# A change to a kernel

A Trainium2 kernel in raw Bass. Each change is traced through the code before it is run; then its result is given, and at the end why.

## The inputs

From the reference program:

~~~python
kernel_name = 'mk_prb_d1_jaxref_r8_6d6c79'
~~~

The reference program's inputs, by name, type and shape:

~~~text
L0_attn_x: float32 [4, 1024, 128]
L0_attn_in_proj_w: float32 [256, 128]
L0_attn_in_proj_b: float32 [256]
L0_attn_conv_w: float32 [128, 1, 4]
L0_attn_conv_b: float32 [128]
L0_attn_x_proj_w: float32 [96, 128]
L0_attn_x_proj_b: float32 [96]
L0_attn_dt_proj_w: float32 [128, 64]
L0_attn_dt_proj_b: float32 [128]
L0_attn_A_log: float32 [1, 16]
L0_attn_D_param: float32 [128]
L0_attn_out_proj_w: float32 [128, 128]
L0_attn_out_proj_b: float32 [128]
L0_attn_skip_proj_w: float32 [128, 128]
L0_attn_skip_proj_b: float32 [128]
L0_ffn_rms_w: float32 [128]
L0_ffn_gate_w: float32 [8, 128]
L0_ffn_W1: float32 [8, 128, 512]
L0_ffn_b1: float32 [8, 512]
L0_ffn_W2: float32 [8, 512, 128]
L0_ffn_b2: float32 [8, 128]
~~~

## The kernel

This version passes the check below. Parts that the changes do not touch are left out, as marked.

~~~python
from contextlib import ExitStack
import concourse.bass as bass
from concourse import mybir
F32 = mybir.dt.float32
BF16 = mybir.dt.bfloat16
I32 = mybir.dt.int32
ALU = mybir.AluOpType
ACT = mybir.ActivationFunctionType
AX_X = mybir.AxisListType.X
P = 128
B, T, D = 4, 1024, 128
N = 16
K = 4
R = 64
E, F = 8, 512
L = 512
HALVES = T // L
CH = B * HALVES
BPC = L // P
NB = CH * BPC
EC = P // N
UNITS = D // EC
UB = UNITS * HALVES
QUADS = 4
FC = F // P
TILES = NB + E - 1
TPB = TILES // (B - 1)
# ... lines 28 to 33 stand in the diff
HEAD = 4
assert HEAD <= UNITS
DVE_P = {15, 31, 14, 30}
DVE_P_LAST = {15, 31, 14, 30, 5, 7, 9, 11, 13, 17, 19, 21, 23, 25, 27, 29}
# ... lines 38 to 59 left out
def block_program(nc, x, w_in, w_x, w_dt, w_out, w_skip, w_gate, w_exp, b1b2, cols, out_b2,
# ... lines 61 to 64 left out
    with ExitStack() as ctx:
        def sb(name, shape, dt=F32):
            return ctx.enter_context(nc.sbuf_tensor(name, shape, dt))
        def sem(name):
            return ctx.enter_context(nc.semaphore(name))
        acc = sb("acc", [P, NB, D])
        dd = sb("dd", [P, CH, 2, L])
        xc = sb("xc", [P, CH, L])
        sres = sb("sres", [P, CH, L])
        hst = sb("hst", [P, UNITS, L])
        xr = hst[:, UNITS // 2:UNITS, :].rearrange("p u (j d) -> p (u j) d", d=D)
        dbu = sb("dbu", [P, RING_B, L])
        ch_ = sb("ch", [P, RING_P, L])
        brep = sb("brep", [P, HALVES, L])
        crep = sb("crep", [P, HALVES, L])
        parts = sb("parts", [P, 3, 2 * L], BF16)
        rest = sb("rest", [P, 2 * L])
        stack = sb("stack", [P, HALVES, 4, 2, L], BF16)
        y1 = sb("y1", [P, L])
        yg = sb("yg", [P, L])
        wst = sb("wst", [P, 2, 2 * F])
        bst = sb("bst", [3, 2, F + D], BF16)
        xs = sb("xs", [P, 2, D])
        xsT = sb("xsT", [P, P])
        th = sb("th", [P, F])
        hid = sb("hid", [P, 2, F])
# ... lines 91 to 101 stand in the diff
        ones = sb("ones", [P, P])
        sel = sb("sel", [P, P], BF16)
        red = sb("red", [P, 4, 32])
        win = sb("win", [P, 2 * D])
        wx = sb("wx", [P, R + 2 * P])
        wdt = sb("wdt", [R, D])
        wout = sb("wout", [P, D])
        wskip = sb("wskip", [P, D])
        wgate = sb("wgate", [P, E])
# ... lines 111 to 116 stand in the diff
        bbp = crep[0:E, :, :].bitcast(BF16).rearrange("p h t -> p (h t)")[:, 0:3 * (F + D)].rearrange("p (k f) -> p k f", k=3)
        stats = sb("stats", [P, NB, 6])
        mv = sb("mv", [P, NB, 2])
        sm = sb("sm", [P, 12, NB])
        rt = hst[:, 2:5, :].rearrange("p u l -> p (u l)").rearrange("p (k e j) -> p k e j", k=6, e=E)
        first = sb("first", [P, E, NB])
# ... lines 123 to 129 stand in the diff
        score = sb("score", [P, NB])
        zero = th
        bank = [ctx.enter_context(nc.psum_tensor(f"bank{i}", [P, 512], F32)) for i in range(8)]
        bank_d, bank_u, bank_y, bank_h, bank_m, bank_f = bank[0:2], bank[2:4], bank[4], bank[5], bank[6], bank[7]
        rows_in = nc.dram_tensor("rows_in", [TILES * P, D], F32, kind="Internal").ap()
        rows_out = nc.dram_tensor("rows_out", [TILES * P, D], F32, kind="Internal").ap()
        bias_parts = nc.dram_tensor("bias_parts", [E, 3, F + D], BF16, kind="Internal").ap()
        part_rows = nc.dram_tensor("part_rows", [D, 3, 2, L], BF16, kind="Internal").ap()
# ... lines 138 to 143 stand in the diff
        tile_x_in = [sem(f"tile_x_in{i}") for i in range(2)]
        tile_w1_in = [sem(f"tile_w1_in{i}") for i in range(2)]
        tile_w2_in = [sem(f"tile_w2_in{i}") for i in range(2)]
# ... lines 147 to 151 left out
        const_made = sem("const_made")
        zero_made = sem("zero_made")
        sel_made = sem("sel_made")
        expa_made = sem("expa_made")
        nega_made = sem("nega_made")
        gatew_made = sem("gatew_made")
        aggregated = sem("aggregated")
# ... lines 159 to 166 stand in the diff
        xt_copied = sem("xt_copied")
        skip_made = sem("skip_made")
        gate_made = sem("gate_made")
        skip_added = sem("skip_added")
        inx_made = sem("inx_made")
        inres_made = sem("inres_made")
        xin_copied = sem("xin_copied")
        tap_made = sem("tap_made")
        conv_step = sem("conv_step")
        pad_made = sem("pad_made")
        xc_made = sem("xc_made")
        sres_made = sem("sres_made")
# ... lines 179 to 184 stand in the diff
        delta_made = sem("delta_made")
        du_made = sem("du_made")
        route = sem("route")
        rexp_made = sem("rexp_made")
        rank_made = sem("rank_made")
        routed = sem("routed")
        bsplit = sem("bsplit")
# ... lines 192 to 203 left out
        hi_made = sem("hi_made")
        rest_made = sem("rest_made")
        mid_made = sem("mid_made")
        lo_made = sem("lo_made")
# ... lines 208 to 213 left out
        hidden = sem("hidden")
        tanh_made = sem("tanh_made")
        gated = sem("gated")
# ... lines 217 to 224 stand in the diff
        BANKS, GROUPS, SLOTS = 2, 2, 2
        CREDITS = [(scanned, BANKS), (mulb, BANKS), (reduced, GROUPS), (down, SLOTS), (hidden, SLOTS), (xs_turned, SLOTS),
                   (gated, 1), (acc_added, 1),
                   (y1_made, 1), (ys_copied, 1), (pool_p, NP), (dve_p, ND), (ys_stored[0], 16), (ys_stored[1], 16)]
        def dd_of(c):
            if isinstance(c, int):
                return dd[:, c, :, :].rearrange("p w t -> p (w t)")
            return dd[:, bass.ds(c, 1), :, :].rearrange("p a w t -> p (a w t)")
# ... lines 233 to 236 left out
        def blocks_of(c):
            if isinstance(c, int):
                return acc[:, BPC * c:BPC * c + BPC, :]
            return acc[:, bass.ds(c * BPC, BPC), :]
        block = ctx.enter_context(nc.Block())
        @block.sync
        def _(sp):
            for credited, n in CREDITS:
                sp.sem_inc(credited, n)
# ... lines 246 to 254 stand in the diff
                    continue
                sp.dma_start(dst[tuple(slice(None) for _ in dst.shape)], src).then_inc(consts_in, 16)
            sp.wait_ge(zero_made, 1)
            sp.dma_start(rows_in[0:TILES // 3 * P, :].rearrange("(n p) d -> p n d", p=P),
                         zero[:, 0:P].unsqueeze(1).broadcast_to([P, TILES // 3, P])).then_inc(rows_zeroed, 16)
            sp.dma_start(rows_in[TILES // 3 * P:2 * TILES // 3 * P, :].rearrange("(n p) d -> p n d", p=P),
                         zero[:, 0:P].unsqueeze(1).broadcast_to([P, TILES // 3, P])).then_inc(rows_zeroed, 16)
            sp.dma_start(rows_in[2 * TILES // 3 * P:, :].rearrange("(n p) d -> p n d", p=P),
                         zero[:, 0:P].unsqueeze(1).broadcast_to([P, TILES // 3, P])).then_inc(rows_zeroed, 16)
            sp.wait_ge(bsplit, 6)
            sp.dma_start(bias_parts, bbp[:, :, :]).then_inc(bias_stored, 16)
            def store_parts(c):
                sp.wait_ge(lo_made, c + 1)
                if not (isinstance(c, int) and c == 0):
                    sp.wait_ge(repd, UNITS * (c - 1) + 1)
                    sp.wait_ge(repu, UNITS * (c - 1) + 1)
                sp.dma_start(part_rows.rearrange("d k w t -> d (k w t)"),
                             parts[:, :, :].rearrange("p k t -> p (k t)")).then_inc(parts_stored, 16)
            def load_stack(c, h):
                sp.wait_ge(parts_stored, 16 * (c + 1))
# ... lines 275 to 280 left out
            sp.wait_ge(bias_stored, 16)
            sp.wait_ge(scattered, 16 * NB)
            sp.wait_ge(routed, 2)
            weights, biases = {}, {}
            def load_rows(b, i):
                t, s = b * TPB + i, i % 2
                sp.wait_ge(xs_turned, t + (1 if i else 2))
                sp.dma_start(xs[:, s, :], rows_in[bass.ds(t * P, P), :]).then_inc(tile_x_in[s], 16)
            def load_w1(b, i):
# ... lines 290 to 293 left out
                sp.wait_ge(hidden, t + (1 if i else 2))
                sp.dma_start(wst[:, s, 0:F], weights[i][:, 0:F]).then_inc(tile_w1_in[s], 16)
                sp.dma_start(bst[:, s, 0:F], biases[i][:, 0:F]).then_inc(tile_w1_in[s], 16)
            def load_w2(b, i):
                t, s = b * TPB + i, i % 2
                sp.wait_ge(down, t + (1 if i else 2))
                sp.dma_start(wst[:, s, F:], weights[i][:, F:]).then_inc(tile_w2_in[s], 16)
                sp.dma_start(bst[:, s, F:], biases[i][:, F:]).then_inc(tile_w2_in[s], 16)
            def store_rows(b, i):
                t, s = b * TPB + i, i % 2
                sp.wait_ge(ys_copied, t + 1 + 1)
                sp.dma_start(rows_out[bass.ds(t * P, P), :], ysb[:, s, :]).then_inc(ys_stored[s], 16)
# ... lines 306 to 328 left out
            for c in range(CH):
                sp.wait_ge(combined, BPC * (c + 1))
                if c == CH - 1:
                    sp.wait_ge(acc_added, CH + 1)
                sp.dma_start(out_blocks[:, BPC * c:BPC * c + BPC, :], acc[:, BPC * c:BPC * c + BPC, :]).then_inc(out_stored, 16)
            sp.wait_ge(out_stored, 16 * CH)
        @block.gpsimd
        def _(pool):
# ... lines 337 to 348 stand in the diff
            for j in range(NB):
                pool.indirect_dma_start(out=rows_in[:, :], out_offset=bass.IndirectOffsetOnAxis(ap=posi[:, j:j + 1], axis=0),
                                        in_=xr[:, j, :], in_offset=None).then_inc(scattered, 16)
            def split_rest(c):
                pool.wait_ge(hi_made, c + 1)
                pool.tensor_tensor(rest[:, :], dd_of(c), parts[:, 0, :], ALU.subtract).then_inc(rest_made, 1)
# ... lines 355 to 363 stand in the diff
                more = not (last and h == HALVES - 1)
                if u == SLOT_REST and more:
                    split_rest(c + 1)
                if u == SLOT_LO and more:
                    split_lo(c + 1)
                if w in (pool_last if last else pool_units):
# ... lines 370 to 372 left out
                    pool.tensor_tensor(ch_[:, u % RING_P, :], hst[:, u, :], crep[:, h, :], ALU.mult).then_inc(pool_p, 1)
# ... lines 374 to 380 left out
                        pool.indirect_dma_start(out=gat[:, j % GAT, :], out_offset=None, in_=rows_out[:, :],
                                                in_offset=bass.IndirectOffsetOnAxis(ap=posi[:, j:j + 1], axis=0)
                                                ).then_inc(gathered[j % GAT], 16)
# ... lines 384 to 438 stand in the diff
            def split_mid(c):
                act.wait_ge(rest_made, c + 1)
                act.activation(parts[:, 1, :], rest[:, :], ACT.Copy).then_inc(mid_made, 1)
            def brep_copy(c, h):
                act.wait_ge(brep_mm, c + 1)
                if not (isinstance(c, int) and c == 0):
                    act.wait_ge(mulb, UNITS * (c - 1) + 1 + BANKS)
                act.activation(brep[:, h, :], bank_f[:, :], ACT.Identity, bias=col[:, 6:7]).then_inc(brep_ready, 1)
            def crep_copy(c, h):
                act.wait_ge(crep_mm, c + 1)
                if not (isinstance(c, int) and c == 0):
                    act.wait_ge(reduced, 4 * (c - 1) + GROUPS)
                act.activation(crep[:, h, :], bank_f[:, :], ACT.Identity, bias=col[:, 7:8]).then_inc(crep_ready, 1)
# ... lines 452 to 463 stand in the diff
                act.wait_ge(xs_turned, b * TPB + i + 1 + SLOTS)
                act.activation(xsT[:, :], bank_m[:, 0:P], ACT.Copy, scale=rms).then_inc(xs_copied, 1)
            def half_tanh(b, i):
# ... lines 467 to 469 left out
                act.activation(th[:, :], bank_h[:, :], ACT.Tanh, scale=0.5).then_inc(tanh_made, 1)
            def copy_rows(b, i):
# ... lines 472 to 474 left out
                act.activation(ysb[:, s, :], bank_m[:, P:2 * P], ACT.Copy).then_inc(ys_copied, 1)
            def slot(b, w, first_one, last):
# ... lines 477 to 498 left out
                if more and u == SLOT_B:
                    brep_copy(c + 1, hn)
# ... lines 501 to 504 left out
        def _(dve):
            steps = [0]
            def stat(ins):
                steps[0] += 1
# ... lines 509 to 562 stand in the diff
                    dve.tensor_copy(xin[1][:, 0:K - 1], xin[0][:, L:L + K - 1]).then_inc(pad_made, 1)
                    dve.wait_ge(pad_made, 2 + c // 2)
                dve.wait_ge(tap_made, c + 1)
                for n, k in enumerate(range(K - 2, -1, -1)):
                    if n:
# ... lines 568 to 579 stand in the diff
                done[0] += 1
                ins.then_inc(route, 1)
                dve.wait_ge(route, done[0])
            def per_token(v):
                return v.unsqueeze(1).broadcast_to([P, E, NB])
            def by_token(v):
                return v.rearrange("p e j -> p j e")
            dve.wait_ge(gate_made, CH)
# ... lines 588 to 593 stand in the diff
            step(dve.tensor_scalar(score[:, :], score[:, :], 0.5, None, ALU.mult))
            step(dve.scalar_tensor_tensor(out=rt[:, 2], in0=rt[:, 0], scalar=0.0, in1=first[:, :, :],
                                          op0=ALU.is_equal, op1=ALU.mult))
            step(dve.tensor_reduce(sm[:, 10, :], by_token(rt[:, 2]), AX_X, ALU.max))
# ... lines 598 to 606 stand in the diff
            step(dve.tensor_scalar(cnti[:, :], cnti[:, :], 7, 7, ALU.logical_shift_right, ALU.logical_shift_left))
            step(dve.tensor_copy(cnt[:, 1, :], cnti[:, :]))
            step(dve.tensor_tensor_scan(cnt[:, 2, :], ones[:, 0:E], cnt[:, 1, :], 0.0, ALU.mult, ALU.add))
            step(dve.tensor_tensor(cnt[:, 3, :], cnt[:, 2, :], cnt[:, 1, :], ALU.subtract))
            step(dve.tensor_tensor(rt[:, 5], within, rt[:, 4], ALU.add))
            step(dve.tensor_tensor(rt[:, 5], rt[:, 5], total, ALU.subtract))
            step(dve.tensor_tensor(rt[:, 5], rt[:, 5], cnt[:, 3, :].unsqueeze(2).broadcast_to([P, E, NB]), ALU.add))
            step(dve.tensor_tensor(rt[:, 5], rt[:, 5], rt[:, 3], ALU.mult))
            step(dve.tensor_reduce(sm[:, 10, :], by_token(rt[:, 5]), AX_X, ALU.add))
            dve.tensor_copy(posi[:, :], sm[:, 10, :]).then_inc(routed, 1)
# ... lines 617 to 639 stand in the diff
                dve.wait_ge(brep_ready, b * HALVES + h + 1)
                dve.tensor_tensor(dbu[:, w % RING_B, :], bank_u[w % 2][:, :], brep[:, h, :], ALU.mult).then_inc(mulb, 1)
            def scan(b, w, last):
# ... lines 643 to 652 left out
                if w == UNITS // 2:
                    dve.wait_ge(scattered, 16 * NB)
                start = hst[:, u, L - 1:L] if h else 0.0
                dve.tensor_tensor_scan(hst[:, u, :], bank_d[w % 2][:, :], dbu[:, w % RING_B, :], start,
                                       ALU.mult, ALU.add).then_inc(scanned, 1)
            drive(0, 0)
            drive(0, 1)
            def combine(j):
                dve.wait_ge(gathered[j % GAT], 16 * (j // GAT + 1))
                dve.scalar_tensor_tensor(out=acc[:, j, :], in0=gat[:, j % GAT, :], scalar=score[:, j:j + 1],
                                         in1=acc[:, j, :], op0=ALU.mult, op1=ALU.add).then_inc(combined, 1)
            def add_skip(c):
                dve.wait_ge(reduced, 4 * (c + 1) + GROUPS)
                dve.scalar_tensor_tensor(out=y1[:, :], in0=row_of(xc, c), scalar=col[:, 4:5], in1=bank_y[:, :],
                                         op0=ALU.mult, op1=ALU.add).then_inc(y1_made, 1)
            def gate_sum(c):
                dve.wait_ge(y1_made, c + 1 + 1)
                dve.wait_ge(proj_made, c)
                dve.tensor_tensor(yg[:, :], y1[:, :], row_of(sres, c), ALU.mult).then_inc(yg_made, 1)
            def add_projection(c):
                dve.wait_ge(proj_made, c + 1)
                dve.tensor_tensor(blocks_of(c), blocks_of(c), bank_f[:, :].rearrange("p (j d) -> p j d", d=D),
                                  ALU.add).then_inc(acc_added, 1)
            def slot(b, w, first_one, last):
# ... lines 677 to 689 left out
                if w in (DVE_P_LAST if last else DVE_P):
# ... lines 691 to 693 left out
                    dve.tensor_tensor(ch_[:, u % RING_P, :], hst[:, u, :], crep[:, h, :], ALU.mult).then_inc(dve_p, 1)
                if not last:
                    for i in range(TPB):
                        if w == slot_gate(i):
# ... lines 698 to 700 left out
                            dve.scalar_tensor_tensor(out=hid[:, i % 2, :], in0=th[:, :], scalar=1.0, in1=bank_h[:, :],
                                                     op0=ALU.add, op1=ALU.mult).then_inc(gated, 1)
# ... lines 703 to 710 left out
            add_skip(CH - 1)
            gate_sum(CH - 1)
            dve.wait_ge(combined, NB)
            add_projection(CH - 1)
        @block.tensor
        def _(pe):
            def turn(c):
                pe.wait_ge(xn_made, BPC * (c + 1))
# ... lines 719 to 737 stand in the diff
                if c >= 1:
                    pe.wait_ge(sres_made, c)
                pe.matmul(bank[6][:, :], win[:, D:2 * D], xt, start=True, stop=True).then_inc(inres_made, 1)
# ... lines 741 to 771 stand in the diff
                    pe.wait_ge(low_copied, CH)
                else:
                    pe.wait_ge(acc_added, c - 1 + 1)
                pe.matmul(bank_f[:, :], wx[:, R:R + P], row_of(xc, c), start=True, stop=True).then_inc(brep_mm, 1)
            def crep_matmul(c):
                pe.wait_ge(brep_ready, c + 1)
                pe.matmul(bank_f[:, :], wx[:, R + P:R + 2 * P], row_of(xc, c), start=True, stop=True).then_inc(crep_mm, 1)
            def rep_u(b, w):
# ... lines 780 to 785 left out
                pe.matmul(bank_u[w % 2][:, :], sel[rows, :], stack[rows, h, m, 1, :], start=True, stop=True,
                          tile_position=(32 * q, 0)).then_inc(repu, 1)
            def rep_d(b, w):
                h, u = divmod(w, UNITS)
                m, q = divmod(u, QUADS)
                pe.wait_ge(scanned, b * UB + w - 1 + BANKS)
                rows = slice(32 * q, 32 * q + 3 * EC)
                pe.matmul(bank_d[w % 2][:, :], sel[rows, :], stack[rows, h, m, 0, :], start=True, stop=True,
# ... lines 794 to 801 stand in the diff
                rep_d(0, w)
            rep_u(0, AHEAD)
            def reduce(b, h, m, last):
# ... lines 805 to 811 left out
                for q in range(QUADS):
                    mm = pe.matmul(bank_y[32 * q:32 * q + 32, :], red[:, m, :], ch_[:, (4 * m + q) % RING_P, :],
                                   start=(m == 0), stop=(m == 3), tile_position=(0, 32 * q))
                mm.then_inc(reduced, 1)
            def project(c):
                pe.wait_ge(yg_made, c + 1)
                pe.wait_ge(crep_ready, c + 2 if not isinstance(c, int) or c < CH - 1 else CH)
                for j in range(BPC):
                    mm = pe.matmul(bank_f[:, P * j:P * j + P], yg[:, P * j:P * j + P], wout[:, :], start=True, stop=True)
                mm.then_inc(proj_made, 1)
            def turn_rows(b, i):
# ... lines 823 to 825 left out
                pe.transpose(bank_m[:, 0:P], xs[:, s, :], ident[:, :]).then_inc(xs_turned, 1)
            def make_hidden(b, i):
# ... lines 828 to 831 left out
                for f in range(FC):
                    o = bank_h[:, P * f:P * f + P]
                    pe.matmul(o, bst[:, s, P * f:P * f + P], onesb[:, :], start=True, stop=False)
                    mm = pe.matmul(o, wst[:, s, P * f:P * f + P], xsT[:, :], start=False, stop=True)
                mm.then_inc(hidden, 1)
            def make_down(b, i):
# ... lines 838 to 843 left out
                for f in range(FC):
                    mm = pe.matmul(bank_m[:, P:2 * P], hid[:, s, P * f:P * f + P],
                                   wst[:, s, F + D * f:F + D * f + D], start=False, stop=(f == FC - 1))
                mm.then_inc(down, 1)
# ... lines 848 to 884 left out
def kernel(**inputs):
# ... lines 886 to 893 left out
    cols = np.stack([at("in_proj_b")[:D], at("in_proj_b")[D:], at("conv_b"), at("dt_proj_b"), at("D_param"),
# ... lines 895 to 899 left out
    sel = np.zeros((P, P), np.float32)
# ... lines 901 to 925 left out
~~~

## The check

Each version is built for the chip and then run in the instruction-level simulator with its race detector on. The run must end, and the outputs must be finite and agree with the reference within bounds. A version can fail by a data race, a semaphore race, a deadlock, NaN or inf, wrong values, a read of memory that it has not written, or a refusal by the build. The simulator fills memory that was never written with NaN and refuses most reads of bytes that still belong to an earlier tile. The race detector takes semaphore waits and drains, with what follows from them, as order. Queue order serves between TensorE's matmuls and transposes, except in the row-tile case below; on another engine it does not order a compute instruction's write after an earlier compute instruction's read, whatever the distance. It also counts as data races, when nothing orders them, two engines on one PSUM bank and 32-partition quadrant, reads included; two matmuls from different row tiles of one tiling mode into one bank and quadrant; and two Pool instructions in which different Q7 cores both read or both write the same 16 partitions, the cores being counted from each operand's start partition. A wait on an engine's compute instruction covers its earlier compute instructions. Most reads of SBUF or PSUM bytes last written under another tensor's name are refused, padding included.

## Change 1, to the kernel above

~~~diff
--- before.py
+++ after.py
@@ -28,6 +28,7 @@
 assert TPB * (B - 1) == TILES
 LN_EPS, RMS_EPS = 1e-5, 1e-6
 SOFTPLUS_CUT = 30.0
+ROOT_MAGIC = float(0x5F3759DF)
 RING_B, RING_P = 4, 8
 GAT = 4
 AHEAD = 2
@@ -91,11 +92,9 @@
         ysb = sb("ysb", [P, 2, D])
         xin = [dbu[:, 0:2, :].rearrange("p a l -> p (a l)")[:, 0:L + K - 1],
                dbu[:, 2:4, :].rearrange("p a l -> p (a l)")[:, 0:L + K - 1]]
+        xn = xr
         conv = [ch_[:, i, :] for i in range(2)]
         low = [ch_[0:R, 2 + i, :] for i in range(2)]
-        soft_z = [ch_[:, 4 + i, :] for i in range(2)]
-        soft_l = [ch_[:, 6 + i, :] for i in range(2)]
-        xn = [hst[:, i, :].rearrange("p (j d) -> p j d", d=D) for i in range(2)]
         gat = sb("gat", [P, GAT, D])
         ident = sb("ident", [P, P])
         strict = sb("strict", [P, P])
@@ -111,6 +110,7 @@
         col = sb("col", [P, 10 + K])
         lowb, rms, cw = col[0:R, 8:9], col[:, 9:10], col[:, 10:10 + K]
         ob = sb("ob", [2, D])
+        bias_rep = sb("bias_rep", [P, D])
         nega = sb("nega", [P, 2])
         onesb = sb("onesb", [3, P], BF16)
         bb = wst[0:E, :, :].rearrange("p s f -> p (s f)")[:, 0:3 * (F + D)].rearrange("p (k f) -> p k f", k=3)
@@ -123,7 +123,7 @@
         cnt = sb("cnt", [P, 6, E])
         cnti = sb("cnti", [P, E], I32)
         posi = sb("posi", [P, NB], I32)
-        tilec = sb("tilec", [1, TILES, E])
+        tilec = yg[0:1, 0:TILES * E].rearrange("p (t e) -> p t e", e=E)
         tcmp = y1[0:1, 0:TILES * E].rearrange("p (t e) -> p t e", e=E)
         tef = sb("tef", [1, TILES])
         tei = sb("tei", [1, TILES], I32)
@@ -138,6 +138,7 @@
         x_in = [sem(f"x_in{c}") for c in range(CH)]
         consts_in = sem("consts_in")
         gate_in = sem("gate_in")
+        proj_in = sem("proj_in")
         rows_zeroed = sem("rows_zeroed")
         bias_stored = sem("bias_stored")
         scattered = sem("scattered")
@@ -159,8 +160,10 @@
         score_made = sem("score_made")
         stat_made = sem("stat_made")
         small = sem("small")
-        ln_made = sem("ln_made")
-        rs_ready = sem("rs_ready")
+        rms_ready = sem("rms_ready")
+        bias_mm = sem("bias_mm")
+        bias_ready = sem("bias_ready")
+        bias_added = sem("bias_added")
         xn_made = sem("xn_made")
         xr_made = sem("xr_made")
         xt_turned = sem("xt_turned")
@@ -179,6 +182,7 @@
         low_made = sem("low_made")
         low_copied = sem("low_copied")
         dt_made = sem("dt_made")
+        x_made = sem("x_made")
         z_made = sem("z_made")
         e_made = sem("e_made")
         l_made = sem("l_made")
@@ -217,8 +221,9 @@
         down = sem("down")
         ys_copied = sem("ys_copied")
         combined = sem("combined")
-        CONSTS = [(win, w_in), (wx, w_x), (wdt, w_dt), (wout, w_out), (wskip, w_skip), (col, cols),
-                  (ob, out_b2), (strict, strict_in), (sel, None),
+        GATE_CONSTS = [(ident, ident_in), (wgate, w_gate), (col, cols)]
+        PROJ_CONSTS = [(win, w_in), (wskip, w_skip), (ob, out_b2)]
+        CONSTS = [(bb[:, 0, :], b1b2), (wx, w_x), (wdt, w_dt), (wout, w_out), (strict, strict_in), (sel, None),
                   (red, red_in), (first, first_in), (tilec, tile_in)]
         x_blocks = x.rearrange("b (n p) d -> p (b n) d", p=P)
         out_blocks = out.rearrange("b (n p) d -> p (b n) d", p=P)
@@ -246,9 +251,10 @@
             for c in range(CH):
                 sp.dma_start(acc[:, BPC * c:BPC * c + BPC, :], x_blocks[:, BPC * c:BPC * c + BPC, :]).then_inc(x_in[c], 16)
                 if c == 1:
-                    sp.dma_start(ident[:, :], ident_in).then_inc(gate_in, 16)
-                    sp.dma_start(wgate[:, :], w_gate).then_inc(gate_in, 16)
-                    sp.dma_start(bb[:, 0, :], b1b2).then_inc(gate_in, 16)
+                    for dst, src in GATE_CONSTS:
+                        sp.dma_start(dst[tuple(slice(None) for _ in dst.shape)], src).then_inc(gate_in, 16)
+                    for dst, src in PROJ_CONSTS:
+                        sp.dma_start(dst[tuple(slice(None) for _ in dst.shape)], src).then_inc(proj_in, 16)
             for dst, src in CONSTS:
                 if src is None:
                     sp.dma_start(rest[:, 0:P], sel_in).then_inc(consts_in, 16)
@@ -337,12 +343,27 @@
             pool.memset(zero[:, :], 0.0).then_inc(zero_made, 1)
             pool.memset(ones[:, :], 1.0).then_inc(const_made, 1)
             pool.memset(onesb[:, :], 1.0).then_inc(const_made, 1)
+            pool.wait_ge(bias_ready, 1)
             for c in range(CH):
-                pool.wait_ge(small, 12)
                 pool.wait_ge(xn_made, BPC * (c + 1))
-                pool.tensor_tensor(xr[:, BPC * c:BPC * c + BPC, :], xn[c % 2],
+                pool.tensor_tensor(blocks_of(c), blocks_of(c), bias_rep[:, :].unsqueeze(1).broadcast_to([P, BPC, D]),
+                                   ALU.add).then_inc(bias_added, 1)
+            pool.wait_ge(rms_ready, 1)
+            for c in range(CH):
+                pool.wait_ge(xt_turned, c + 1)
+                pool.tensor_tensor(xr[:, BPC * c:BPC * c + BPC, :], xr[:, BPC * c:BPC * c + BPC, :],
                                    sm[:, 9, BPC * c:BPC * c + BPC].unsqueeze(2).broadcast_to([P, BPC, D]),
                                    ALU.mult).then_inc(xr_made, 1)
+            def bias(n, ins):
+                ins.then_inc(bsplit, 1)
+                pool.wait_ge(bsplit, n)
+            pool.wait_ge(consts_in, 16 * len(CONSTS))
+            bias(1, pool.tensor_scalar(bb[:, 0, F:], bb[:, 0, F:], 2.0, None, ALU.mult))
+            bias(2, pool.tensor_copy(bbp[:, 0, :], bb[:, 0, :]))
+            bias(3, pool.tensor_tensor(bb[:, 1, :], bb[:, 0, :], bbp[:, 0, :], ALU.subtract))
+            bias(4, pool.tensor_copy(bbp[:, 1, :], bb[:, 1, :]))
+            bias(5, pool.tensor_tensor(bb[:, 2, :], bb[:, 1, :], bbp[:, 1, :], ALU.subtract))
+            bias(6, pool.tensor_copy(bbp[:, 2, :], bb[:, 2, :]))
             pool.wait_ge(xr_made, CH)
             pool.wait_ge(rows_zeroed, 48)
             pool.wait_ge(routed, 1)
@@ -355,9 +376,6 @@
             def split_lo(c):
                 pool.wait_ge(mid_made, c + 1)
                 pool.tensor_tensor(parts[:, 2, :], rest[:, :], parts[:, 1, :], ALU.subtract).then_inc(lo_made, 1)
-            pool.wait_ge(sel_made, 1)
-            split_rest(0)
-            split_lo(0)
             def slot(b, w, first_one, last):
                 h, u = divmod(w, UNITS)
                 c = b * HALVES + h
@@ -384,55 +402,66 @@
             batches(pool, slot)
         @block.scalar
         def _(act):
-            def rsqrt_guess(n, src, lg, guess):
-                act.wait_ge(small, n)
-                act.activation(lg, src, ACT.Ln).then_inc(ln_made, 1)
-                act.wait_ge(ln_made, 1 if n == 1 else 3)
-                act.activation(guess, lg, ACT.Exp, scale=-0.5).then_inc(ln_made, 1)
-            rsqrt_guess(1, sm[:, 0, :], sm[:, 1, :], sm[:, 2, :])
-            rsqrt_guess(8, sm[:, 5, :], sm[:, 6, :], sm[:, 7, :])
-            act.wait_ge(consts_in, 16 * len(CONSTS))
-            act.activation(nega[:, 0:1], col[:, 5:6], ACT.Exp).then_inc(expa_made, 1)
-            act.activation(sel[:, :], rest[:, 0:P], ACT.Copy).then_inc(sel_made, 1)
-            for c in range(CH):
+            def turned(c):
                 act.wait_ge(xt_turned, c + 1)
                 act.activation(dd[:, c, 1, :], bank[c % 2][:, :], ACT.Copy).then_inc(xt_copied, 1)
+            def halves(c):
                 act.wait_ge(inx_made, c + 1)
                 if c >= 2:
                     act.wait_ge(conv_step, 3 * (c - 1))
                     act.wait_ge(pad_made, 1 + c // 2)
                 act.activation(xin[c % 2][:, K - 1:], bank[5][:, :], ACT.Identity, bias=col[:, 0:1]).then_inc(xin_copied, 1)
+                act.wait_ge(inres_made, c + 1)
+                act.activation(sres[:, c, :], bank[6][:, :], ACT.Silu, bias=col[:, 1:2]).then_inc(sres_made, 1)
                 act.wait_ge(xin_copied, c + 1)
                 if c >= 2:
                     act.wait_ge(xc_made, c - 1)
                 act.activation(conv[c % 2], xin[c % 2][:, K - 1:], ACT.Identity, bias=col[:, 2:3],
                                scale=cw[:, K - 1:K]).then_inc(tap_made, 1)
-                act.wait_ge(inres_made, c + 1)
-                act.activation(sres[:, c, :], bank[6][:, :], ACT.Silu, bias=col[:, 1:2]).then_inc(sres_made, 1)
-                if c >= 1:
-                    act.wait_ge(conv_step, 3 * c)
-                    act.activation(xc[:, c - 1, :], conv[(c - 1) % 2], ACT.Silu).then_inc(xc_made, 1)
-            act.wait_ge(conv_step, 3 * CH)
-            act.activation(xc[:, CH - 1, :], conv[(CH - 1) % 2], ACT.Silu).then_inc(xc_made, 1)
-            act.wait_ge(route, 3)
-            act.activation(rt[:, 1], rt[:, 0], ACT.Exp).then_inc(rexp_made, 1)
-            def soft(c):
+            def convolved(c):
+                act.wait_ge(conv_step, 3 * (c + 1))
+                act.activation(xc[:, c, :], conv[c % 2], ACT.Silu).then_inc(xc_made, 1)
+            turned(0)
+            act.wait_ge(bias_mm, 1)
+            act.activation(bias_rep[:, :], bank[7][:, 0:D], ACT.Copy).then_inc(bias_ready, 1)
+            turned(1)
+            halves(0)
+            halves(1)
+            for c in range(2, CH):
+                turned(c)
+            convolved(0)
+            for c in range(2, CH):
+                halves(c)
+                convolved(c - 1)
+                if c == 2:
+                    act.wait_ge(route, 3)
+                    act.activation(rt[:, 1], rt[:, 0], ACT.Exp).then_inc(rexp_made, 1)
+                    act.activation(nega[:, 0:1], col[:, 5:6], ACT.Exp).then_inc(expa_made, 1)
+                    act.wait_ge(consts_in, 16 * len(CONSTS))
+                    act.activation(sel[:, :], rest[:, 0:P], ACT.Copy).then_inc(sel_made, 1)
+            convolved(CH - 1)
+            def exponential(c):
                 act.wait_ge(z_made, c + 1)
-                act.activation(soft_z[c % 2], soft_z[c % 2], ACT.Exp).then_inc(e_made, 1)
+                act.activation(dd[:, c, 0, :], dd[:, c, 0, :], ACT.Exp).then_inc(e_made, 1)
+            def logarithm(c):
                 act.wait_ge(e_made, c + 1)
-                if c >= 2:
-                    act.wait_ge(delta_made, c - 1)
-                act.activation(soft_l[c % 2], soft_z[c % 2], ACT.Ln, bias=1.0).then_inc(l_made, 1)
+                act.activation(dd[:, c, 0, :], dd[:, c, 0, :], ACT.Ln, bias=1.0).then_inc(l_made, 1)
             for c in range(CH):
                 act.wait_ge(low_made, c + 1)
                 if c >= 2:
                     act.wait_ge(dt_made, c - 1)
-                act.activation(low[c % 2], bank[7][0:R, :], ACT.Identity, bias=lowb).then_inc(low_copied, 1)
+                act.activation(low[c % 2], bank[6 + c % 2][0:R, :], ACT.Identity, bias=lowb).then_inc(low_copied, 1)
                 if c >= 1:
-                    soft(c - 1)
-            soft(CH - 1)
+                    act.wait_ge(dt_made, c)
+                    act.activation(dd[:, c - 1, 1, :], bank[(c - 1) % 2][:, :], ACT.Identity, bias=col[:, 3:4]).then_inc(x_made, 1)
+                if c >= 2:
+                    exponential(c - 2)
+            act.wait_ge(dt_made, CH)
+            act.activation(dd[:, CH - 1, 1, :], bank[(CH - 1) % 2][:, :], ACT.Identity, bias=col[:, 3:4]).then_inc(x_made, 1)
+            exponential(CH - 2)
+            exponential(CH - 1)
             def split_hi(c):
-                act.wait_ge(du_made, CH)
+                act.wait_ge(du_made, (1 if c == 0 else CH) if isinstance(c, int) else CH)
                 if not (isinstance(c, int) and c == 0):
                     act.wait_ge(parts_stored, 16 * c)
                 act.activation(parts[:, 0, :], dd_of(c), ACT.Copy).then_inc(hi_made, 1)
@@ -452,12 +481,17 @@
             def decay(b, w):
                 act.wait_ge(repd, b * UB + w + 1)
                 act.activation(bank_d[w % 2][:, :], bank_d[w % 2][:, :], ACT.Exp, scale=nega[:, 1:2]).then_inc(exped, 1)
-            act.wait_ge(nega_made, 1)
+            logarithm(0)
+            logarithm(1)
+            brep_copy(0, 0)
             split_hi(0)
-            brep_copy(0, 0)
+            logarithm(2)
             act.wait_ge(bias_stored, 16)
             crep_copy(0, 0)
             split_mid(0)
+            for c in range(3, CH):
+                logarithm(c)
+            act.wait_ge(nega_made, 1)
             decay(0, 0)
             decay(0, 1)
             def gain(b, i):
@@ -509,54 +543,44 @@
                 ins.then_inc(small, 1)
                 dve.wait_ge(small, steps[0])
             dve.memset(xin[0][:, 0:K - 1], 0.0).then_inc(pad_made, 1)
-            for j in range(NB):
-                if j % BPC == 0:
-                    dve.wait_ge(x_in[j // BPC], 16)
-                dve.bn_stats(stats[:, j, :], acc[:, j, :]).then_inc(stat_made, 1)
-            dve.wait_ge(stat_made, NB)
-            for j in range(NB):
-                dve.bn_aggr(mv[:, j, :], stats[:, j, :]).then_inc(aggregated, 1)
-            dve.wait_ge(aggregated, NB)
-            var = mv[:, :, 1]
-            stat(dve.tensor_scalar(sm[:, 0, :], var, LN_EPS, None, ALU.add))
-            def newton(value, guess, tmp, result):
-                stat(dve.tensor_tensor(tmp, guess, guess, ALU.mult))
-                stat(dve.tensor_tensor(tmp, tmp, value, ALU.mult))
-                stat(dve.tensor_scalar(tmp, tmp, -0.5, 1.5, ALU.mult, ALU.add))
-                stat(dve.tensor_tensor(result, guess, tmp, ALU.mult))
-            dve.wait_ge(ln_made, 2)
-            newton(sm[:, 0, :], sm[:, 2, :], sm[:, 3, :], sm[:, 4, :])
-            stat(dve.tensor_tensor(sm[:, 8, :], var, sm[:, 4, :], ALU.mult))
+            def inverse_root(value, result, tmp):
+                stat(dve.tensor_scalar(result.bitcast(I32), value.bitcast(I32), 1, None, ALU.logical_shift_right))
+                stat(dve.tensor_scalar(result.bitcast(I32), result.bitcast(I32), -1.0, ROOT_MAGIC, ALU.mult, ALU.add))
+                for _ in range(3):
+                    stat(dve.tensor_tensor(tmp, result, result, ALU.mult))
+                    stat(dve.scalar_tensor_tensor(out=tmp, in0=tmp, scalar=-0.5, in1=value, op0=ALU.mult, op1=ALU.mult))
+                    stat(dve.scalar_tensor_tensor(out=result, in0=tmp, scalar=1.5, in1=result, op0=ALU.add, op1=ALU.mult))
+            def statistics(lo, hi):
+                blocks = slice(BPC * lo, BPC * hi)
+                for j in range(BPC * lo, BPC * hi):
+                    if j % BPC == 0:
+                        dve.wait_ge(x_in[j // BPC], 16)
+                    dve.bn_stats(stats[:, j, :], acc[:, j, :]).then_inc(stat_made, 1)
+                dve.wait_ge(stat_made, BPC * hi)
+                for j in range(BPC * lo, BPC * hi):
+                    dve.bn_aggr(mv[:, j, :], stats[:, j, :]).then_inc(aggregated, 1)
+                dve.wait_ge(aggregated, BPC * hi)
+                stat(dve.tensor_scalar(sm[:, 0, blocks], mv[:, blocks, 1], LN_EPS, None, ALU.add))
+                inverse_root(sm[:, 0, blocks], sm[:, 4, blocks], sm[:, 3, blocks])
+            def normalise(c):
+                for j in range(BPC):
+                    n = BPC * c + j
+                    dve.tensor_scalar(xn[:, n, :], acc[:, n, :], mv[:, n, 0:1], sm[:, 4, n:n + 1],
+                                      ALU.subtract, ALU.mult).then_inc(xn_made, 1)
+            statistics(0, 1)
+            normalise(0)
+            statistics(1, 2)
+            normalise(1)
+            dve.wait_ge(gate_in, 16 * len(GATE_CONSTS))
+            dve.tensor_scalar(wgate[:, :], wgate[:, :], rms, None, ALU.mult).then_inc(gatew_made, 1)
+            statistics(2, CH)
+            for c in range(2, CH):
+                normalise(c)
+            stat(dve.tensor_tensor(sm[:, 8, :], mv[:, :, 1], sm[:, 4, :], ALU.mult))
             stat(dve.tensor_tensor(sm[:, 8, :], sm[:, 8, :], sm[:, 4, :], ALU.mult))
             stat(dve.tensor_scalar(sm[:, 5, :], sm[:, 8, :], RMS_EPS, None, ALU.add))
-            def normalise(c):
-                if c >= 2:
-                    dve.wait_ge(xt_turned, c - 1)
-                    dve.wait_ge(xr_made, c - 1)
-                for j in range(BPC):
-                    n = BPC * c + j
-                    dve.tensor_scalar(xn[c % 2][:, j, :], acc[:, n, :], mv[:, n, 0:1], sm[:, 4, n:n + 1],
-                                      ALU.subtract, ALU.mult).then_inc(xn_made, 1)
-            normalise(0)
-            dve.wait_ge(ln_made, 4)
-            newton(sm[:, 5, :], sm[:, 7, :], sm[:, 3, :], sm[:, 9, :])
-            normalise(1)
-            dve.wait_ge(gate_in, 48)
-            dve.wait_ge(consts_in, 16 * len(CONSTS))
-            dve.tensor_scalar(wgate[:, :], wgate[:, :], rms, None, ALU.mult).then_inc(gatew_made, 1)
-            made = [0]
-            def bias(ins):
-                made[0] += 1
-                ins.then_inc(bsplit, 1)
-                dve.wait_ge(bsplit, made[0])
-            bias(dve.tensor_scalar(bb[:, 0, F:], bb[:, 0, F:], 2.0, None, ALU.mult))
-            bias(dve.tensor_copy(bbp[:, 0, :], bb[:, 0, :]))
-            bias(dve.tensor_tensor(bb[:, 1, :], bb[:, 0, :], bbp[:, 0, :], ALU.subtract))
-            bias(dve.tensor_copy(bbp[:, 1, :], bb[:, 1, :]))
-            bias(dve.tensor_tensor(bb[:, 2, :], bb[:, 1, :], bbp[:, 1, :], ALU.subtract))
-            bias(dve.tensor_copy(bbp[:, 2, :], bb[:, 2, :]))
-            dve.wait_ge(expa_made, 1)
-            dve.tensor_scalar(nega[:, 1:2], nega[:, 0:1], -1.0, None, ALU.mult).then_inc(nega_made, 1)
+            inverse_root(sm[:, 5, :], sm[:, 9, :], sm[:, 3, :])
+            dve.tensor_copy(sm[:, 7, 0:1], sm[:, 9, 0:1]).then_inc(rms_ready, 1)
             def convolve(c):
                 if c % 2:
                     dve.wait_ge(xin_copied, c)
@@ -568,12 +592,13 @@
                         dve.wait_ge(conv_step, 3 * c + n)
                     dve.scalar_tensor_tensor(out=conv[c % 2], in0=xin[c % 2][:, k:k + L], scalar=cw[:, k:k + 1],
                                              in1=conv[c % 2], op0=ALU.mult, op1=ALU.add).then_inc(conv_step, 1)
-            for c in range(CH):
+            def add_skip_projection(c):
                 dve.wait_ge(skip_made, c + 1)
-                dve.tensor_tensor(acc[:, BPC * c:BPC * c + BPC, :], acc[:, BPC * c:BPC * c + BPC, :],
-                                  bank[2 + c % 2][:, :].rearrange("p (j d) -> p j d", d=D), ALU.add).then_inc(skip_added, 1)
-                if c + 2 < CH:
-                    normalise(c + 2)
+                dve.wait_ge(bias_added, c + 1)
+                dve.tensor_tensor(blocks_of(c), blocks_of(c), bank[2 + c % 2][:, :].rearrange("p (j d) -> p j d", d=D),
+                                  ALU.add).then_inc(skip_added, 1)
+            for c in range(2):
+                add_skip_projection(c)
                 convolve(c)
             done = [0]
             def step(ins):
@@ -588,6 +613,8 @@
             step(dve.tensor_tensor(rt[:, 0], bank[4][:, 0:NB * E].rearrange("p (j e) -> p e j", e=E), per_token(sm[:, 9, :]), ALU.mult))
             step(dve.tensor_reduce(sm[:, 10, :], by_token(rt[:, 0]), AX_X, ALU.max))
             step(dve.tensor_tensor(rt[:, 0], rt[:, 0], per_token(sm[:, 10, :]), ALU.subtract))
+            add_skip_projection(2)
+            convolve(2)
             dve.wait_ge(rexp_made, 1)
             step(dve.tensor_reduce(sm[:, 11, :], by_token(rt[:, 1]), AX_X, ALU.add))
             step(dve.reciprocal(score[:, :], sm[:, 11, :]))
@@ -598,9 +625,13 @@
             step(dve.tensor_tensor(rt[:, 3], rt[:, 2], per_token(sm[:, 10, :]), ALU.is_equal))
             one_hot = done[0]
             assert one_hot == 9
+            add_skip_projection(3)
+            convolve(3)
+            dve.wait_ge(expa_made, 1)
+            dve.tensor_scalar(nega[:, 1:2], nega[:, 0:1], -1.0, None, ALU.mult).then_inc(nega_made, 1)
             dve.wait_ge(rank_made, 1)
-            within = bank[2][:, 0:E * NB].rearrange("p (e j) -> p e j", e=E)
-            total = bank[2][:, E * NB:2 * E * NB].rearrange("p (e j) -> p e j", e=E)
+            within = bank[7][:, 0:E * NB].rearrange("p (e j) -> p e j", e=E)
+            total = bank[7][:, E * NB:2 * E * NB].rearrange("p (e j) -> p e j", e=E)
             for e in range(E):
                 step(dve.tensor_tensor_scan(rt[:, 4, e, :], ones[:, 0:NB], total[:, e, :], 0.0, ALU.mult, ALU.add))
             step(dve.tensor_scalar(cnti[:, :], rt[:, 4, :, NB - 1], float(P - 1), None, ALU.add))
@@ -617,23 +648,34 @@
             step(dve.tensor_tensor(tcmp[:, :, :], tilec[:, :, :], cnt[0:1, 2, :].unsqueeze(1).broadcast_to([1, TILES, E]), ALU.is_ge))
             step(dve.tensor_reduce(tef[:, :], tcmp[:, :, :], AX_X, ALU.add))
             dve.tensor_scalar(tei[:, :], tef[:, :], float(E - 1), None, ALU.min).then_inc(routed, 1)
-            def cut(c):
-                dve.wait_ge(dt_made, c + 1)
-                if c >= 2:
-                    dve.wait_ge(l_made, c - 1)
-                dve.tensor_scalar(soft_z[c % 2], bank[c % 2][:, :], col[:, 3:4], SOFTPLUS_CUT, ALU.add, ALU.min).then_inc(z_made, 1)
-            cut(0)
+            for c in range(4, CH):
+                add_skip_projection(c)
+                convolve(c)
             for c in range(CH):
-                if c + 1 < CH:
-                    cut(c + 1)
+                dve.wait_ge(x_made, c + 1)
+                dve.tensor_scalar(dd[:, c, 0, :], dd[:, c, 1, :], SOFTPLUS_CUT, None, ALU.min).then_inc(z_made, 1)
+            def delta(c):
                 dve.wait_ge(l_made, c + 1)
-                dve.scalar_tensor_tensor(out=dd[:, c, 0, :], in0=bank[c % 2][:, :], scalar=col[:, 3:4], in1=soft_l[c % 2],
-                                         op0=ALU.add, op1=ALU.max).then_inc(delta_made, 1)
-                if c >= 1:
-                    dve.wait_ge(delta_made, c)
-                    dve.tensor_tensor(dd[:, c - 1, 1, :], dd[:, c - 1, 0, :], xc[:, c - 1, :], ALU.mult).then_inc(du_made, 1)
-            dve.wait_ge(delta_made, CH)
-            dve.tensor_tensor(dd[:, CH - 1, 1, :], dd[:, CH - 1, 0, :], xc[:, CH - 1, :], ALU.mult).then_inc(du_made, 1)
+                dve.tensor_tensor(dd[:, c, 0, :], dd[:, c, 0, :], dd[:, c, 1, :], ALU.max).then_inc(delta_made, 1)
+            def delta_u(c):
+                dve.wait_ge(delta_made, c + 1)
+                dve.tensor_tensor(dd[:, c, 1, :], dd[:, c, 0, :], xc[:, c, :], ALU.mult).then_inc(du_made, 1)
+            delta(0)
+            delta_u(0)
+            delta(1)
+            delta_u(1)
+            dve.wait_ge(sel_made, 1)
+            dve.wait_ge(hi_made, 1)
+            dve.tensor_tensor(rest[:, :], dd_of(0), parts[:, 0, :], ALU.subtract).then_inc(rest_made, 1)
+            delta(2)
+            delta_u(2)
+            dve.wait_ge(mid_made, 1)
+            dve.tensor_tensor(parts[:, 2, :], rest[:, :], parts[:, 1, :], ALU.subtract).then_inc(lo_made, 1)
+            for c in range(3, CH):
+                delta(c)
+                if c > 3:
+                    delta_u(c - 1)
+            delta_u(CH - 1)
             def drive(b, w):
                 h, u = divmod(w, UNITS)
                 dve.wait_ge(repu, b * UB + w + 1)
@@ -719,19 +761,17 @@
                 if c >= 2:
                     pe.wait_ge(xt_copied, c - 1)
                 for j in range(BPC):
-                    mm = pe.transpose(bank[c % 2][:, P * j:P * j + P], xn[c % 2][:, j, :], ident[:, :])
+                    mm = pe.transpose(bank[c % 2][:, P * j:P * j + P], xn[:, BPC * c + j, :], ident[:, :])
                 mm.then_inc(xt_turned, 1)
-            pe.wait_ge(gate_in, 48)
-            turn(0)
-            for c in range(CH):
-                if c + 1 < CH:
-                    turn(c + 1)
-                if c == 0:
-                    pe.wait_ge(consts_in, 16 * len(CONSTS))
-                    pe.wait_ge(const_made, 2)
-                    pe.wait_ge(gatew_made, 1)
+            def gate_logits(c):
                 pe.wait_ge(xt_copied, c + 1)
+                for n in range(BPC * c, BPC * c + BPC):
+                    o = P * (n - BPC * c)
+                    mm = pe.matmul(bank[4][:, E * n:E * n + E], dd[:, c, 1, o:o + P], wgate[:, :], start=True, stop=True)
+                mm.then_inc(gate_made, 1)
+            def projections(c):
                 xt = dd[:, c, 1, :]
+                pe.wait_ge(xt_copied, c + 1)
                 if c >= 1:
                     pe.wait_ge(xin_copied, c)
                 pe.matmul(bank[5][:, :], win[:, 0:D], xt, start=True, stop=True).then_inc(inx_made, 1)
@@ -741,31 +781,50 @@
                 if c >= 2:
                     pe.wait_ge(skip_added, c - 1)
                 for j in range(BPC):
-                    o = bank[2 + c % 2][:, P * j:P * j + P]
-                    pe.matmul(o, ones[0:2, :], ob[:, :], start=True, stop=False)
-                    mm = pe.matmul(o, xt[:, P * j:P * j + P], wskip[:, :], start=False, stop=True)
+                    mm = pe.matmul(bank[2 + c % 2][:, P * j:P * j + P], xt[:, P * j:P * j + P], wskip[:, :],
+                                   start=True, stop=True)
                 mm.then_inc(skip_made, 1)
-                for j in range(BPC):
-                    n = BPC * c + j
-                    mm = pe.matmul(bank[4][:, E * n:E * n + E], xt[:, P * j:P * j + P], wgate[:, :], start=True, stop=True)
-                mm.then_inc(gate_made, 1)
-            pe.wait_ge(route, 9)
-            pe.wait_ge(skip_added, CH)
-            pe.matmul(bank[2][:, 0:E * NB], strict[:, :], rt[:, 3].rearrange("p e j -> p (e j)"), start=True, stop=True)
-            pe.matmul(bank[2][:, E * NB:2 * E * NB], ones[:, :], rt[:, 3].rearrange("p e j -> p (e j)"),
-                      start=True, stop=True).then_inc(rank_made, 1)
+            pe.wait_ge(gate_in, 16 * len(GATE_CONSTS))
+            turn(0)
+            pe.wait_ge(proj_in, 16 * len(PROJ_CONSTS))
+            pe.wait_ge(const_made, 2)
+            pe.matmul(bank[7][:, 0:D], ones[0:2, :], ob[:, :], start=True, stop=True).then_inc(bias_mm, 1)
+            turn(1)
+            projections(0)
+            projections(1)
+            pe.wait_ge(gatew_made, 1)
+            gate_logits(0)
+            gate_logits(1)
+            for c in range(2, CH):
+                turn(c)
+                if c >= 3:
+                    gate_logits(c - 1)
+            gate_logits(CH - 1)
+            for c in range(2, CH):
+                projections(c)
+                if c == 3:
+                    pe.wait_ge(route, 9)
+                    pe.wait_ge(bias_ready, 1)
+                    pe.wait_ge(consts_in, 16 * len(CONSTS))
+                    one_hot = rt[:, 3].rearrange("p e j -> p (e j)")
+                    pe.matmul(bank[7][:, 0:E * NB], strict[:, :], one_hot, start=True, stop=True)
+                    pe.matmul(bank[7][:, E * NB:2 * E * NB], ones[:, :], one_hot, start=True, stop=True).then_inc(rank_made, 1)
             def low_rank(c):
                 pe.wait_ge(xc_made, c + 1)
-                if c >= 1:
-                    pe.wait_ge(low_copied, c)
-                pe.matmul(bank[7][0:R, :], wx[:, 0:R], xc[:, c, :], start=True, stop=True).then_inc(low_made, 1)
+                if c == 0:
+                    pe.wait_ge(sres_made, CH)
+                if c == 1:
+                    pe.wait_ge(routed, 1)
+                if c >= 2:
+                    pe.wait_ge(low_copied, c - 1)
+                pe.matmul(bank[6 + c % 2][0:R, :], wx[:, 0:R], xc[:, c, :], start=True, stop=True).then_inc(low_made, 1)
             low_rank(0)
             for c in range(CH):
                 if c + 1 < CH:
                     low_rank(c + 1)
                 pe.wait_ge(low_copied, c + 1)
                 if c >= 2:
-                    pe.wait_ge(delta_made, c - 1)
+                    pe.wait_ge(x_made, c - 1)
                 pe.matmul(bank[c % 2][:, :], wdt[:, :], low[c % 2], start=True, stop=True).then_inc(dt_made, 1)
             def brep_matmul(c):
                 if isinstance(c, int) and c == 0:
@@ -794,8 +853,7 @@
                           tile_position=(32 * q, 0)).then_inc(repd, 1)
             brep_matmul(0)
             crep_matmul(0)
-            pe.wait_ge(du_made, CH)
-            pe.wait_ge(routed, 2)
+            pe.wait_ge(x_made, CH)
             pe.wait_ge(sel_made, 1)
             for w in range(AHEAD):
                 rep_u(0, w)
~~~

### Trace

1. Hunks in order.
 - A constant `ROOT_MAGIC` is added.
 - `xn = xr` (`hst` units 8 to 15) replaces `xn` in `hst` units 0 and 1; `soft_z` and `soft_l` go.
 - `bias_rep` [128,128] is added, and `tilec` moves into `yg`.
 - New semaphores: `proj_in`, `rms_ready`, `bias_mm`, `bias_ready`, `bias_added`, `x_made`. `ln_made` and `rs_ready` go.
 - Constants are split into `GATE_CONSTS` (3, `gate_in`), `PROJ_CONSTS` (3, `proj_in`) and `CONSTS` (`consts_in`, including `strict`, `sel`, `first`, `tilec`, `bb`, `wx`).
 - Pool gains the bias add into `acc`, in-place RMS scaling of `xr`, and the bias split; it loses the first rest/lo split.
 - ACT is reordered. Softplus now works in `dd[:, c, 0/1, :]`, and `low` uses banks 6 and 7.
 - DVE: an integer-shift inverse root, chunked statistics, skip adds and convolutions interleaved with routing, the first rest/lo split added, and `wait_ge(consts_in, ...)` removed.
 - PE: gate and projections are split, ranks go to bank 7, and a new `consts_in` wait stands after `projections(3)`.

2. Shapes. NB = 32, CH = 8, BPC = 4, UNITS = 16, TILES = 39. `xr` is 8·512 = 4096 = 32·128 elements. `rt` lies in `hst` units 2 to 4 with 6·8·32 = 1536 = 3·512 elements, apart from `xn`. `tilec` takes 39·8 = 312 of 512 elements in `yg`, and `yg`'s own first write, in `gate_sum`, comes much later. `bias_rep` adds 512 bytes per partition, while `tilec` frees 1248. Space does not grow.

3. Does Pool's bias add disturb DVE's reads of `acc`? Pool waits `xn_made >= 4*(c+1)`. That covers the four `normalise(c)` reads and, earlier on DVE, `bn_stats` of the chunk. DVE's own add then waits `bias_added >= c+1`. Pool's scaling of `xr` waits `xt_turned`, which covers the transposes reading `xn`, and `rms_ready`, which covers `sm[:, 9]`. These are ordered.

4. Inverse root: every instruction goes through `stat`, which waits on `small`. The shift acts on I32 views; the multiply-add of the shifted value runs in fp32 and rounds a first guess only, which three Newton steps refine. The ALU's 2^24 exactness limit costs only low bits of that guess.

5. PSUM. Bank 7 first holds the bias; ACT copies it (`bias_ready`), and PE waits `bias_ready` before the rank matmuls. DVE reads the ranks before `routed`, and `low_rank(1)` waits `routed >= 1` before overwriting bank 7. `low_rank(0)` in bank 6 waits `sres_made >= 8`. Later pairs wait `low_copied >= c-1`, which matches alternating banks. Banks 0 and 1 are reused for dt after `x_made >= c-1`. No two-engine overlap appears here.

6. Softplus in place. `x_made` writes `dd[:, c, 1]` after `dt_made`, a PE wait that covers the earlier matmuls reading `xt`. DVE writes `dd[:, c, 0]` after `x_made`, then `z_made`, `e_made`, `l_made`, `delta_made` and `du_made` follow in a chain. In the last loop c = 3 does `delta(3)`; c = 4 does `delta(4)` and `delta_u(3)`; c = 7 does `delta_u(6)`; then `delta_u(7)`. All eight are done. `split_hi(0)` needs only `du_made >= 1`, since it reads chunk 0.

7. Deadlock? `exponential(c-2)` on ACT needs `z_made >= c-1`, which needs `x_made >= c-1`, issued one trip before. DVE's rank wait needs `projections(3)`, which needs `skip_added >= 2`, `xt_copied >= 4` and ACT's `xin` and `sres` copies of chunks up to 2; ACT stops at c == 2 for `route >= 3` and for `consts_in`, both reachable. No cycle is seen.

8. Which waits left with the removed DVE block? The old code had `dve.wait_ge(gate_in, 48)` and `dve.wait_ge(consts_in, 16 * len(CONSTS))` before scaling `wgate`. Now only `gate_in >= 48` remains. DVE's readers of constants: `rms` and `cw` live in `col`, now under `gate_in`, so covered. `tilec` is read after `rank_made`, whose matmul PE issued after its `consts_in` wait, so covered. `rest` and `sel` go through `sel_made`, after ACT's `consts_in` wait. There remains `first`.

9. `first` is filled by `(first, first_in)` in `CONSTS`, signalled only by `consts_in`. DVE reads it in `step(dve.scalar_tensor_tensor(out=rt[:, 2], in0=rt[:, 0], scalar=0.0, in1=first[:, :, :], ...`. Counting steps: logits 1, max 2, subtract 3, sum 4, reciprocal 5, halving 6, this one 7, max 8, `is_equal` 9, agreeing with `assert one_hot == 9`. So it precedes the `rank_made` wait.

10. Does some other wait before step 7 imply `consts_in`?
 - `gate_made >= 8`: PE has by then waited `gate_in`, `proj_in`, `const_made`, `gatew_made` and copies. PE's `consts_in` wait comes later, inside c == 3 of the projections.
 - `skip_made >= 3`: `projections(2)`, again before it.
 - `bias_added >= 3`: Pool's `consts_in` wait comes after both chunk loops and cannot be inherited from an earlier add.
 - `tap_made >= 3` and `pad_made`: ACT's `halves(2)`, before its `consts_in` wait.
 - `rexp_made >= 1`: ACT issues the `rt[:, 1]` exponential, then the `nega` one, and only then `act.wait_ge(consts_in, ...)`. The increment precedes the wait.
 - `route`, `small`, `xn_made`, `x_in`, `gate_in`: none counts the `first` transfer.
Nothing closes it.

11. Could issue order on SP serve? The gate and projection loads are issued before `CONSTS`, so their completion says nothing about `first`. The Trainium skill's DMA engine page states that DMAs of one queue are not ordered in completion and that only the full semaphore count shows that data has landed. Hence the write of `first` and DVE's read of it are unordered.

12. Weighing. The read at route step 7 has no path from the `first` transfer on any schedule, so a detector that goes by waits should report it even if the bytes land early. If they land late on a chip, never-written bytes would be read instead, but that needs a slow transfer: the read comes after eight chunks of statistics and transposes. The expected first failure is a data race on `first` between the load and VectorE.

Verdict before the run: it fails with a data race (chance of passing: 6 in 100).

### Result

The version failed with a data race.

~~~text
RaceCondition: Single-core race (core 0)
READ(first) without proper synchronization with prior op WRITE(first) that updates consts_in to 128, but this READ only waited on consts_in >= 0. The prior op is SDMA packets on HWDGE queue of SP (qSPDynamicHW) engines 0,1,2,3,4,5,6,7,8,9,10,11,12,13,14,15 (#21 on engine 0).
Prior Instruction I-87 :  SP DMACopy out=[dt.float32@first_set:[[256, 128], [1, 256]]] in=[dt.float32@in_first_dram_set:[[256, 128], [1, 256]]] queue=qSPDynamicHW mode=Copy oob_is_err=True cce_op=AluOpType.bypass single_packet=False ant_dge_precooked=True  update:S[consts_in]+=16
Current Instruction I-2297 : DVE TensorScalarPtr wait:S[route]>=6 out=[dt.float32@hst_set+1536:[[8192, 128], [1, 256]]] in=[dt.float32@hst_set+1024:[[8192, 128], [1, 256]], 0, dt.float32@first_set:[[256, 128], [1, 256]]] op0=AluOpType.is_equal reverse0=False op1=AluOpType.mult reverse1=False apply_transpose=False is_tensor_scalar_addr=False is_scalar_tensor_tensor=True is_tensor_tensor_scan=False negate_second_output=False  update:S[route]++1
~~~

## Trying a fix

Steps 8 to 10 of the trace found this fault. `READ(first)` is routing step 7, which waits `route` >= 6. `first` is the eighth of nine entries in `CONSTS`, so its load brings `consts_in` to 128. VectorE must wait for all 144.

~~~diff
--- before.py
+++ after.py
@@ -620,4 +620,5 @@
             step(dve.reciprocal(score[:, :], sm[:, 11, :]))
             step(dve.tensor_scalar(score[:, :], score[:, :], 0.5, None, ALU.mult))
+            dve.wait_ge(consts_in, 16 * len(CONSTS))
             step(dve.scalar_tensor_tensor(out=rt[:, 2], in0=rt[:, 0], scalar=0.0, in1=first[:, :, :],
                                           op0=ALU.is_equal, op1=ALU.mult))
~~~

The full count of 144 orders the load of `first` before its only printed VectorE read. The printed load loop needs nothing from VectorE, so no deadlock is expected. Other printed readers of `CONSTS` stand behind `consts_in`, `rank_made` or `sel_made`. The remaining risk is a later race that this one hid, in the in-place softplus, the shared banks or the left-out slots; the printed hand-overs there appear ordered. Chance of passing: 82 in 100.

The patched version passed the check.

The run confirms that a VectorE wait for the full count closes the race on `first` and that no second fault stood behind it in the simulator; the patched version was not run on a chip. The patch cures the fault and adds no order beyond need while the loads share `consts_in`, since only its full count tells that one of them has landed. It gives up overlap of the other `CONSTS` loads with routing steps 7 to 9 and with what VectorE issues from there to its `tap_made` wait in `convolve(3)`; from that wait on the full count already held, because ScalarE waits for it before `halves(3)`. No other printed place needs mending.

## Why change 1 failed

The deciding rule is from the Trainium skill's DMA page: only the full semaphore count says that the data has landed. Before the change, VectorE's `dve.wait_ge(consts_in, 16 * len(CONSTS))` ahead of the `wgate` scaling protected each of its later reads of what `CONSTS` then loaded. The change drops that wait, and no wait left before routing step 7 brings VectorE the full count. A chip has no order here either, so a late load could give wrong routing; how late it lands there is not run.

The trace in hindsight. The cause was the right one, and steps 8 to 10 decided it. Step 10 books `pad_made` under ScalarE's `halves(2)`, while VectorE increments it itself; it brings no order with the load either way. Step 12's fallback, never-written bytes read on a slow load, is not run. The patched version adds one wait and nothing else, and passes, so in the simulator the doubts of steps 3, 5, 6 and 7 (Pool's add into `acc`, bank 7's reuse, softplus in place, deadlock) are settled; that says nothing about the chip.

To carry over. When a change splits one load semaphore into several and drops an engine's wait on the old one, list each loaded tensor that the engine still reads, with the semaphore that now signals it. For the engine's first read of each, find an earlier wait for that semaphore's full count, or for something that is itself ordered after the full count.
